# A change to a kernel

A Trainium2 kernel in raw Bass. Each change is traced through the code before it is run; then its result is given, and at the end why.

## The inputs

From the reference program:

~~~python
kernel_name = 'mk_seq_preln_d1_jaxref_r4_e22d92'
~~~

The reference program's inputs, by name, type and shape:

~~~text
L0_attn_x: float32 [4, 2048, 256]
L0_attn_mask: int32 [4, 512]
L0_attn_Wq: float32 [256, 256]
L0_attn_bq: float32 [256]
L0_attn_Wk: float32 [256, 256]
L0_attn_bk: float32 [256]
L0_attn_Wv: float32 [256, 256]
L0_attn_bv: float32 [256]
L0_attn_Wo: float32 [256, 256]
L0_attn_bo: float32 [256]
L0_ffn_router_w: float32 [8, 256]
L0_ffn_w1: float32 [8, 512, 256]
L0_ffn_b1: float32 [8, 512]
L0_ffn_w2: float32 [8, 256, 512]
L0_ffn_b2: float32 [8, 256]
~~~

## The kernel

This version passes the check below. Parts that the changes do not touch are left out, as marked.

~~~python
import math
from contextlib import ExitStack
import concourse.bass as bass
from concourse import mybir
F32, F16, BF16 = mybir.dt.float32, mybir.dt.float16, mybir.dt.bfloat16
I32, U32 = mybir.dt.int32, mybir.dt.uint32
ACT = mybir.ActivationFunctionType
ALU = mybir.AluOpType
AX = mybir.AxisListType
P = 128
B, S, D = 4, 2048, 256
H, HD = 16, 16
E, F = 8, 512
T = B * S
C = 128
STEPS = S // C
KC = D // P
VC = HD + 1
HC = H // KC
PAIRS = H // 2
STACK = 3 * 2 * HD
FC = F // P
MT = 256
CAP = T + MT
NT = (2 * T + E * (MT - 1)) // MT
DUMMY = E * CAP
ROWS = DUMMY + E * MT
ROW = D + 4
TOKEN, PROB1, PROB2, FIRST = range(D, ROW)
WS = 16.0
QS = 0.5
EPS = 1e-5
DEN_EPS = 1e-6 * QS * QS
C_IDENT, C_IOTA8, C_CAPS, C_TRI8, C_TILES = 0, 128, 136, 144, 208
C_POW, C_LN, C_PAD = 280, 284, 285
# ... lines 36 to 42 stand in the diff
    f = np.zeros((P, C_END), np.float32)
    f[:, C_IDENT:C_IDENT + P] = np.eye(P)
    f[:, C_IOTA8:C_IOTA8 + E] = np.arange(E)
    f[:, C_CAPS:C_CAPS + E] = np.arange(E) * CAP
    f[:, C_TRI8:C_TRI8 + E * E] = (np.arange(E)[:, None] >= np.arange(E)).reshape(-1)
# ... lines 48 to 51 left out
    f[:, C_TOKEN:] = p[:, None] + (C * np.arange(STEPS)[:, None] + S * np.arange(B)).reshape(-1)
    h = np.zeros((P, H_END), np.float16)
    h[:, H_TRI:H_TRI + P] = p[:, None] < p
    h[:, H_ONES:] = 1
# ... lines 56 to 62 stand in the diff
    xg_dram = nc.dram_tensor("expert_in", (ROWS, ROW), F32, kind="Internal").ap()
    x_steps = x.rearrange("(b i p) d -> i p b d", b=B, p=C)
    out_steps = out[0:T].rearrange("(b i p) d -> i p b d", b=B, p=C)
    with ExitStack() as ctx:
        def sem(name):
            return ctx.enter_context(nc.semaphore(name))
        def sb(name, shape, dt, where=ctx):
            return where.enter_context(nc.sbuf_tensor(name, shape, dt))
        def ps(name):
            return ctx.enter_context(nc.psum_tensor(name, [P, 512], F32))
        w1s = sb("w1s", [P, 2, E * KC, F], F16)
        was = sb("was", [P, 2, 4, KC, D], F16)
        cfs = sb("cfs", [P, C_END], F32)
        chs = sb("chs", [P, H_END], F16)
        cbs = sb("cbs", [P, B_END], BF16)
# ... lines 78 to 82 left out
        att = ExitStack()
# ... lines 84 to 86 left out
        vhl = sb("vhl", [P, 2, 2, B, H * VC], F16, att)
        v = sb("v", [P, 2, B, H, VC], F32, att)
        qf = sb("qf", [P, 2, 2, B * C], F32, att)
        kf = sb("kf", [P, 2, B * C], F32, att)
# ... lines 91 to 97 stand in the diff
        w1raw = sb("w1raw", [P, F], F32, att)
        xs = sb("xs", [P, B, D], F32, att)
        xr = sb("xr", [P, 2, B, D], F32, att)
# ... lines 101 to 105 left out
        st2 = sb("st2", [P, B, 6], F32, att)
        mv2 = sb("mv2", [P, B, 3], F32, att)
        ve2 = sb("ve2", [P, B], F32, att)
        rs2 = sb("rs2", [P, B], F32, att)
# ... lines 110 to 120 stand in the diff
        xn2 = sb("xn2", [P, 2, B, ROW], F32, att)
        xn2T = sb("xn2T", [P, 2, KC, C], F32, att)
        lg = sb("lg", [P, B, E], F32, att)
# ... lines 124 to 131 stand in the diff
        pos = sb("pos", [P, B, E], F32, att)
        sel = sb("sel", [P, B, 2, E], F32, att)
        cur = sb("cur", [P, 2, 2 * B], I32, att)
        tiles_f = sb("tiles_f", [P, 3, E], F32, att)
        tiles_i = sb("tiles_i", [P, E], I32, att)
# ... lines 137 to 143 stand in the diff
        first_i = spare[0:1, 512:512 + 2 * NT].bitcast(I32).rearrange("p (a t) -> p a t", a=2)
        moe = ExitStack()
        w2s = sb("w2s", [P, 2, E, FC, D], F16, moe)
        w2raw = sb("w2raw", [P, E, FC, D], F32, moe)
# ... lines 148 to 159 left out
        pF = [ps("pF0"), ps("pF1")]
        pS = [ps("pS0"), ps("pS1")]
        pO = ps("pO")
        pA = ps("pA")
# ... lines 164 to 170 stand in the diff
        route_copy = lambda c, b: xn[:, b] if c == STEPS + 1 else xn2T[:, b % 2].rearrange("p k n -> p (k n)")
        score_bank = lambda front, n: (pS + pF)[n] if not front else pS[n % 2]
        LOGITS, POS, COUNT = KC * C, KC * C + B * E, KC * C + 2 * B * E
        consts_in = sem("consts_in")
        cf_in = sem("cf_in")
# ... lines 176 to 182 stand in the diff
        ones_set = sem("ones_set")
        zero_set = sem("zero_set")
# ... lines 185 to 187 left out
        ln1_st, ln1_mv, ln1_ve, ln1_rs = sem("ln1_st"), sem("ln1_mv"), sem("ln1_ve"), sem("ln1_rs")
        ln1_sh = sem("ln1_sh")
# ... lines 190 to 208 stand in the diff
        tail_done, tail_out, tab = sem("tail_done"), sem("tail_out"), sem("tab")
        TAB = 18
        RT = 10
        def front_of(j, c):
            return 2 * j + c, j + c // 2
# ... lines 214 to 242 left out
        def tiles(engine, body, first=-2):
# ... lines 244 to 252 left out
        def feature_rows(m, par):
            return qf[:, par, m] if m < 2 else kf[:, m - 2]
        def carry_wait(engine):
            engine.sem_inc(passed[engine.engine], 1)
        block = ctx.enter_context(nc.Block())
        @block.sync
        def _(sp):
# ... lines 260 to 268 left out
            def body(j, c, front=True, back=True):
                i, _ = front_of(j, c)
                r, _ = front_of(j, c - 2)
                fr, ro, nx = front and real(j, c), real(j, c - 2), front and real(j, c + 1)
# ... lines 273 to 278 left out
                if fr:
                    par = c % 2
# ... lines 281 to 331 left out
            def load(j, c):
# ... lines 333 to 344 left out
                sp.dma_start(xg[:, c % 2], xg_dram[bass.ds(row, MT), :].rearrange("(s p) d -> p s d", p=P)).then_inc(xg_in[c % 2], 16)
            tiles(sp, load, 0)
        @block.tensor
        def _(pe):
# ... lines 349 to 355 left out
            def body(j, c, front=True, back=True):
                i, _ = front_of(j, c)
                s, _ = front_of(j, c - 1)
                r, _ = front_of(j, c - 2)
                q, _ = front_of(j, c - 3)
                fr, bk, ro, sc = front and real(j, c), back and real(j, c - 1), real(j, c - 2), real(j, c - 3)
                turn_k = front and real(j, c - 1)
                par, sp_ = c % 2, (c - 1) % 2
                first_s, first_r = c == 1, c == 2
                def x_transposes(k):
# ... lines 366 to 369 left out
                    for b in range(B):
                        mm = nc.tensor.transpose(pF[k][:, b * C:(b + 1) * C], xn[:, b, k * P:(k + 1) * P], ident)
                    mm.then_inc(xT_ps, 1)
                def project(m):
                    if m == 0:
# ... lines 375 to 388 stand in the diff
                        mm = split3(pF[n][:, (b % 2) * D:(b % 2 + 1) * D], lambda a, k: xT[:, a, k, b * C:(b + 1) * C],
                                    lambda a, k: was[:, a, 2, k], KC)
                    mm.then_inc(v_ps, 1)
                def k_rows(n):
                    if n == 0:
                        pe.wait_ge(qk_f, 4 * s + 4)
# ... lines 395 to 402 left out
                    mm.then_inc(kn_ps, 1)
                def scores(b, n):
# ... lines 405 to 409 left out
                    elif not (first_s and 4 * b + n < 2):
                        pe.wait_ge(sc_lo, g - 1 if fr or b == 0 else g - 3)
                    o = score_bank(fr, n)
                    nc.tensor.matmul(o[:], ident16, mask16, start=True, stop=False, skip_group_check=True)
                    for e in range(2):
                        pr = 2 * n + e
                        mm = nc.tensor.matmul(o[:, e * 2 * C:(e + 1) * 2 * C], kst[0:STACK, sp_, pr, b * C:(b + 1) * C],
                                              qst[0:STACK, sp_, pr, :, b * C:(b + 1) * C], start=False, stop=(e == 1),
                                              skip_group_check=True)
                    mm.then_inc(sc_ps, 1)
                def attend(b):
# ... lines 421 to 425 left out
                    if not (first_s and b == 0):
                        pe.wait_ge(at_done, g)
# ... lines 428 to 433 stand in the diff
                        for a, b_ in ((0, 0), (0, 1), (1, 0)):
                            mm = nc.tensor.matmul(pO[:, h * VC:(h + 1) * VC], ahl[:, b % 2, a, h * C:(h + 1) * C],
                                                  vhl[:, sp_, b_, b, h * VC:(h + 1) * VC], start=False,
                                                  stop=(h == H - 1 and a == 1), skip_group_check=True)
                    mm.then_inc(o_ps, 1)
# ... lines 439 to 445 left out
                def out_transpose(s, b):
                    g = 4 * s + b
                    pe.wait_ge(at_done, g + 1)
# ... lines 449 to 451 left out
                def out_project(s, b):
# ... lines 453 to 456 left out
                    split3(pA[:, D:2 * D], lambda a, k: aT[:, a, k], lambda a, k: was[:, a, 3, k], KC).then_inc(wo_ps, 1)
                def route_transpose(b):
                    g = 4 * r + b
                    pe.wait_ge(xn2_done, g + 1)
                    if b == 0 and not first_r:
                        pe.wait_ge(slot_done, r)
                    for k in range(KC):
                        mm = nc.tensor.transpose(route_bank(c, b)[:, k * C:(k + 1) * C], xn2[:, c % 2, b, k * P:(k + 1) * P], ident)
                    mm.then_inc(xn2T_ps, 1)
                def route_logits(b):
                    g = 4 * r + b
                    pe.wait_ge(xn2T_done, g + 1)
                    for k in range(KC):
# ... lines 470 to 473 left out
                def route_positions():
                    pe.wait_ge(cnt_done, q + 1)
                    o = pR[:, POS:POS + B * E]
                    nc.tensor.matmul(o, chs[:, H_TRI:H_TRI + P], cnt[:].rearrange("p b e -> p (b e)"), start=True, stop=False,
                                     skip_group_check=True)
                    for d in range(1, B):
                        nc.tensor.matmul(o[:, d * E:], chs[:, H_ONES:H_ONES + P],
                                         cnt[:, 0:B - d].rearrange("p b e -> p (b e)"), start=False, stop=False,
                                         skip_group_check=True)
# ... lines 483 to 626 left out
        def _(act):
# ... lines 628 to 642 left out
            for w in range(4):
                nc.scalar.activation(was[:, 0, w], raw.rearrange("p (w k n) -> p w k n", w=4, k=KC)[:, w], ACT.Copy,
                                     scale=WS).then_inc(wsplit_hi, 1)
            act.wait_ge(cf_in, 16)
            act.wait_ge(consts_in, CONSTS)
            def body(j, c, front=True, back=True):
                i, _ = front_of(j, c)
                s, _ = front_of(j, c - 1)
                r, _ = front_of(j, c - 2)
                q, _ = front_of(j, c - 3)
                fr, bk, ro, sc = front and real(j, c), back and real(j, c - 1), real(j, c - 2), real(j, c - 3)
                turn_k, nx = front and real(j, c - 1), front and real(j, c + 1)
                par = c % 2
                def kn_rows(n):
                    act.wait_ge(kn_ps, 2 * s + 1 + n)
                    if c >= 2:
                        act.wait_ge(u_ps, 4 * s)
                    nc.scalar.activation(kn[:, 2 * n:2 * n + 2].rearrange("p b d -> p (b d)"), pU[:], ACT.Copy).then_inc(kn_done, 1)
                def score_hi(b, n):
                    g = 16 * s + 4 * b + n
                    act.wait_ge(sc_ps, g + 1)
                    if n == 0 and not (c == 1 and b < 2):
                        act.wait_ge(o_ps, 4 * s + b - 1)
                    nc.scalar.activation(ahl[:, b % 2, 0, n * 4 * C:(n + 1) * 4 * C], score_bank(fr, n)[:], ACT.Relu).then_inc(sc_hi, 1)
                def x_hi(k):
# ... lines 668 to 670 left out
                    nc.scalar.activation(xT[:, 0, k], pF[k][:], ACT.Copy).then_inc(xT_hi, 1)
                def feature_in(m):
# ... lines 673 to 687 stand in the diff
                    if c >= 1:
                        act.wait_ge(q_out if m < 2 else k_out, 16 * i)
                    nc.scalar.activation(qkhl[:, m // 2, m % KC], feature_rows(m, par), ACT.Copy).then_inc(qk_hi, 1)
                def v_high():
                    act.wait_ge(v_done, 2 * i + 2)
                    if c >= 2:
                        act.wait_ge(o_ps, 4 * (i - 1))
                    nc.scalar.activation(vhl[:, par, 0].rearrange("p b n -> p (b n)"),
                                         v[:, par].rearrange("p b h c -> p (b h c)"), ACT.Copy).then_inc(v_hi, 1)
                def row_copy(b):
# ... lines 698 to 701 left out
                    nc.scalar.activation(route_copy(c, b), route_bank(c, b)[:, 0:KC * C],
                                         ACT.Copy).then_inc(xn2T_done, 1)
                def out_hi(s, b):
                    g = 4 * s + b
                    act.wait_ge(aT_ps, g + 1)
# ... lines 707 to 714 stand in the diff
                if bk:
                    score_hi(0, 0)
                if ro:
                    out_hi(r, 3)
                if bk:
                    score_hi(0, 1)
# ... lines 721 to 728 stand in the diff
                if fr and c >= 2:
                    w1_high()
                if fr:
                    feature_in(0)
# ... lines 733 to 743 stand in the diff
                if bk:
                    score_hi(1, 0)
                if fr:
                    qk_high(0)
                    feature_in(2)
# ... lines 749 to 754 stand in the diff
                    out_hi(s, 0)
                    score_hi(1, 2)
                    score_hi(1, 3)
                if ro:
# ... lines 759 to 784 left out
                left = c == 1 and not front
# ... lines 786 to 797 left out
            def w2_high(n):
                act.wait_ge(w2_in[n], 16)
                nc.scalar.activation(w2s[:, 0, n * W2E:(n + 1) * W2E].rearrange("p e f d -> p (e f d)"),
                                     w2raw[:, n * W2E:(n + 1) * W2E].rearrange("p e f d -> p (e f d)"), ACT.Copy,
                                     scale=WS).then_inc(w2_hi, 1)
# ... lines 803 to 805 left out
            def tile(j, c):
                t, _ = front_of(j, c)
                p1 = (c + 1) % 2
                def gelus():
                    e = act.value_load(table[0:1, 1, bass.ds(t + 1, 1)], min_val=0, max_val=E - 1)
                    if c + 1 >= 2:
                        act.wait_ge(g_lo, t)
                    for f in range(FC):
                        act.wait_ge(h_ps, 2 * t + 3 + f // 2)
                        nc.scalar.activation(g[:, p1, f], hidden[p1][f // 2][:, (f % 2) * MT:(f % 2 + 1) * MT], ACT.Gelu,
                                             bias=b1s[:, bass.ds(e * FC + f, 1)], scale=1.0 / WS).then_inc(gelu, 1)
                def rows_high():
                    act.wait_ge(gt_ps, t + 3)
                    if c + 2 >= 2:
                        act.wait_ge(h_ps, 2 * t + 2)
                    nc.scalar.activation(gT[:, c % 2, 0], rows_T[c % 2][:], ACT.Copy).then_inc(gt_hi, 1)
                if c == -1:
                    rows_high()
                if is_tile(j, c + 1):
                    gelus()
                if c != -1 and is_tile(j, c + 2):
                    rows_high()
                if is_tile(j, c + 1):
                    act.wait_ge(gelu, 4 * t + 8)
                    if c + 1 >= 2:
                        act.wait_ge(y_ps, t)
                    nc.scalar.activation(ghl[:, p1, 0].rearrange("p f n -> p (f n)"), g[:, p1].rearrange("p f n -> p (f n)"),
                                         ACT.Copy).then_inc(g_hi, 1)
# ... lines 834 to 836 left out
        def _(dve):
# ... lines 838 to 844 left out
            def norm_moments(i, st, mv, ve, sems):
                dve.wait_ge(sems[0], 4 * i + 4)
                carry_wait(dve)
                for b in range(B):
                    V.bn_aggr(mv[:, b, 0:2], st[:, b]).then_inc(sems[1], 1)
                dve.wait_ge(sems[1], 4 * i + 4)
                V.tensor_reduce(ve[:], mv[:, :, 1:3], AX.X, ALU.add).then_inc(sems[2], 1)
            def stats2(s, b):
                dve.wait_ge(x1_done, 4 * s + b + 1)
                V.bn_stats(st2[:, b], x1[:, b]).then_inc(ln2_st, 1)
# ... lines 855 to 858 left out
            def norm1_shift(i, first=False):
# ... lines 860 to 862 left out
                V.scalar_tensor_tensor(sh1[:], mv1[:, :, 0], -1.0, rs1[:], ALU.mult, ALU.mult).then_inc(ln1_sh, 1)
            def body(j, c, front=True, back=True):
                i, _ = front_of(j, c)
                s, _ = front_of(j, c - 1)
                r, rh = front_of(j, c - 2)
                q, qh = front_of(j, c - 3)
                fr, bk, ro, sc = front and real(j, c), back and real(j, c - 1), real(j, c - 2), real(j, c - 3)
                nx = front and real(j, c + 1)
                par, sp_, rp, qp = c % 2, (c - 1) % 2, c % 2, (c - 3) % 2
                def score_lo(b, n):
                    dve.wait_ge(sc_hi, 16 * s + 4 * b + n + 1)
                    cols = slice(n * 4 * C, (n + 1) * 4 * C)
                    V.scalar_tensor_tensor(ahl[:, b % 2, 1, cols], score_bank(fr, n)[:], 0.0, ahl[:, b % 2, 0, cols], ALU.max,
                                           ALU.subtract).then_inc(sc_lo, 1)
# ... lines 877 to 901 stand in the diff
                    if not (c == 1 and b < 2):
                        dve.wait_ge(state_new, g - 1)
                    V.tensor_tensor(ut[:, b % 2], pU[:, 0:KC * HC * VC], block_mask, ALU.mult).then_inc(ut_done, 1)
                def out_lo(s, b):
                    g = 4 * s + b
                    dve.wait_ge(aT_hi, g + 1)
                    V.tensor_tensor(aT[:, 1].rearrange("p k n -> p (k n)"), pA[:, 0:KC * C], aT[:, 0].rearrange("p k n -> p (k n)"),
                                    ALU.subtract).then_inc(aT_lo, 1)
                def residual(s, b, buffer):
                    g = 4 * s + b
                    dve.wait_ge(wo_ps, g + 1)
                    if b == 0:
                        dve.wait_ge(xr_done, s + 1)
                        if c >= 2:
                            dve.wait_ge(x1_out, 16 * s)
                            dve.wait_ge(xn2_done, 4 * s)
                    V.scalar_tensor_tensor(x1[:, b], pA[:, D:2 * D], 1.0 / WS, xr[:, buffer, b], ALU.mult, ALU.add).then_inc(x1_done, 1)
                    stats2(s, b)
                def values(n):
# ... lines 921 to 923 left out
                    V.scalar_tensor_tensor(v[:, par, 2 * n:2 * n + 2, :, 0:HD],
# ... lines 925 to 930 stand in the diff
                    ins.then_inc(rt, 1)
                    dve.wait_ge(rt, RT * step + links[0])
                def router():
# ... lines 934 to 936 left out
                    carry_wait(dve)
                    for b in range(B):
                        ins = V.max(mx[:, b], lg[:, b])
                    link(r, ins)
# ... lines 941 to 947 stand in the diff
                                            cfs[:, C_IOTA8:C_IOTA8 + E].unsqueeze(1).to_broadcast([P, 2 * B, E]),
                                            ixf[:].rearrange("p b t -> p (b t)").unsqueeze(2).to_broadcast([P, 2 * B, E]), ALU.is_equal))
                    V.tensor_tensor(cnt[:], oh[:, :, 0], oh[:, :, 1], ALU.add).then_inc(cnt_done, 1)
                def row_data():
# ... lines 952 to 962 stand in the diff
                        dve.wait_ge(base_set, 1)
                    link(q, V.tensor_tensor(pos[:], pR[:, POS:POS + B * E].rearrange("p (b e) -> p b e", b=B),
                                            base[:].unsqueeze(1).to_broadcast([P, B, E]), ALU.add))
                    link(q, V.tensor_tensor(sel[:], oh[:], pos[:].unsqueeze(2).to_broadcast([P, B, 2, E]), ALU.mult))
                    if c >= 5:
                        dve.wait_ge(scat_out[qp], 128 * qh)
                    with nc.allow_low_precision("whole numbers below 2**24"):
# ... lines 970 to 979 stand in the diff
                if c == 0:
# ... lines 981 to 992 left out
                    score_lo(0, 2)
# ... lines 994 to 1004 stand in the diff
                    row_data()
                if bk:
# ... lines 1007 to 1038 stand in the diff
                    state_part(1)
                if nx:
# ... lines 1041 to 1062 left out
                if fr:
                    values(1)
                if bk:
# ... lines 1066 to 1073 stand in the diff
                if c == 0:
                    V.tensor_copy(dummy_token[:], cfs[:, C_PAD + 2:C_PAD + PADS]).then_inc(pads_set, 1)
                    for n in range(2):
                        V.tensor_copy(pads[:, n, TOKEN:TOKEN + 1], cfs[:, C_PAD + n:C_PAD + n + 1]).then_inc(pads_set, 1)
            norm1_stats(0)
            norm_moments(0, st1, mv1, ve1, (ln1_st, ln1_mv, ln1_ve))
            norm1_shift(0, first=True)
            dve.wait_ge(cf_in, 16)
# ... lines 1082 to 1088 stand in the diff
                V.scalar_tensor_tensor(was[:, 1, w], raw[:, w], WS, was[:, 0, w], ALU.mult, ALU.subtract).then_inc(wsplit_lo, 1)
            attention_weight(0)
            V.memset(pads[:].rearrange("p s d -> p (s d)"), 0.0)
            def w2_low(n):
                dve.wait_ge(w2_hi, n + 1)
                lot = lambda x: x.rearrange("p e f d -> p (e f d)")
                V.scalar_tensor_tensor(lot(w2s[:, 1, n * W2E:(n + 1) * W2E]), lot(w2raw[:, n * W2E:(n + 1) * W2E]), WS,
                                       lot(w2s[:, 0, n * W2E:(n + 1) * W2E]), ALU.mult, ALU.subtract).then_inc(w2_lo, 1)
# ... lines 1097 to 1129 left out
            def tile(j, c):
                t, th = front_of(j, c)
                if is_tile(j, c + 2):
                    dve.wait_ge(gt_hi, t + 3)
                    V.tensor_tensor(gT[:, c % 2, 1], rows_T[c % 2][:], gT[:, c % 2, 0], ALU.subtract).then_inc(gt_lo, 1)
                if is_tile(j, c + 1):
                    p1 = (c + 1) % 2
                    dve.wait_ge(g_hi, t + 2)
                    V.tensor_tensor(ghl[:, p1, 1].rearrange("p f n -> p (f n)"), g[:, p1].rearrange("p f n -> p (f n)"),
                                    ghl[:, p1, 0].rearrange("p f n -> p (f n)"), ALU.subtract).then_inc(g_lo, 1)
                if is_tile(j, c + 2):
                    mine = tile_expert[:, bass.ds(t + 2, 1)]
                    dve.wait_ge(xg_in[c % 2], 16 * (j + (c + 2) // 2 + 1))
                    if c + 2 >= 1:
                        dve.wait_ge(meta, t + 2)
                    V.scalar_tensor_tensor(either[:, 0], xg[:, c % 2, :, FIRST], mine, xg[:, c % 2, :, PROB1], ALU.is_equal,
                                           ALU.mult).then_inc(which, 1)
                    V.scalar_tensor_tensor(either[:, 1], xg[:, c % 2, :, FIRST], mine, xg[:, c % 2, :, PROB2], ALU.not_equal,
                                           ALU.mult).then_inc(which, 1)
                    V.tensor_copy(row_token[:, bass.ds(t + 2, 1)].rearrange("p t s -> p (t s)"), xg[:, c % 2, :, TOKEN])
                    dve.wait_ge(which, 2 * t + 6)
                    V.tensor_tensor(row_prob[:, bass.ds(t + 2, 1)].rearrange("p t s -> p (t s)"), either[:, 0], either[:, 1],
                                    ALU.add).then_inc(meta, 1)
                if is_tile(j, c):
                    e = dve.value_load(table[0:1, 1, bass.ds(t, 1)], min_val=0, max_val=E - 1)
                    dve.wait_ge(y_ps, t + 1)
                    if c == 0:
                        dve.wait_ge(b2_in, 16)
                    if c >= 2:
                        dve.wait_ge(added[c % 2], ADDED0 + 32 * (j + c // 2))
                    V.scalar_tensor_tensor(yt[:, c % 2], y_bank[c % 2][:].rearrange("p (s d) -> p s d", s=2), 1.0 / WS,
                                           b2s[:, bass.ds(e, 1)].to_broadcast([P, 2, D]), ALU.mult, ALU.add).then_inc(y_biased, 1)
                    dve.wait_ge(y_biased, t + 1)
                    for s in range(MT // P):
                        weight = row_prob[:, bass.ds(t, 1), s:s + 1].rearrange("p t s -> p (t s)")
                        V.tensor_scalar(yt[:, c % 2, s], yt[:, c % 2, s], weight, None, ALU.mult).then_inc(y_done, 1)
            tiles(dve, tile)
        @block.gpsimd
        def _(pool):
            G = nc.gpsimd
            pool.wait_ge(cf_in, 16)
            def rstd(i, ve, rs, made, done):
                pool.wait_ge(made, i + 1)
                G.tensor_tensor(rs[:], ve[:], cfs[:, C_POW:C_POW + B], ALU.pow).then_inc(done, 1)
            def add_bo(i, c):
                pool.wait_ge(xr_in, 16 * i + 16)
                G.tensor_tensor(xr[:, c % 2], xr[:, c % 2], bos[:].unsqueeze(1).to_broadcast([P, B, D]), ALU.add).then_inc(xr_done, 1)
# ... lines 1177 to 1195 stand in the diff
                def state_add(b):
                    g = 4 * s + b
                    pool.wait_ge(ut_done, g + 1)
                    pool.wait_ge(o_ps, g + 1)
                    sb_ = state[:, b].rearrange("p k n -> p (k n)")
                    G.tensor_tensor(sb_, sb_, ut[:, b % 2], ALU.add).then_inc(state_new, 1)
                def scatter(b):
                    if b == 0:
                        pool.wait_ge(slot_done, q + 1)
                        carry_wait(pool)
                    for t in range(2):
                        G.indirect_dma_start(xg_dram, bass.IndirectOffsetOnAxis(ap=cur[:, qp, 2 * b + t:2 * b + t + 1], axis=0),
                                             xn2[:, qp, b], None).then_inc(scat_out[qp], 16)
                def v_low():
                    pool.wait_ge(v_hi, i + 1)
                    G.tensor_tensor(vhl[:, par, 1].rearrange("p b n -> p (b n)"), v[:, par].rearrange("p b h c -> p (b h c)"),
# ... lines 1212 to 1233 stand in the diff
                    rstd(i + 1, ve1, rs1, ln1_ve, ln1_rs)
                if sc:
# ... lines 1236 to 1246 left out
                if sc:
# ... lines 1248 to 1253 stand in the diff
                    pool.wait_ge(pads_set, 3)
                    for n in range(2):
                        G.dma_start(out[T + n * P:T + (n + 1) * P], pads[:, n, 0:D]).then_inc(added[n], ADDED0)
            rstd(0, ve1, rs1, ln1_ve, ln1_rs)
            for hf in range(2):
                G.memset(qst[:, hf].bitcast(F32).rearrange("p a b c -> p (a b c)"), 0.0).then_inc(qst_zero, 1)
            pool.wait_ge(consts_in, CONSTS)
            iterations(pool, body)
            def tile(j, c):
                t, _ = front_of(j, c)
                if not is_tile(j, c):
                    return
                even = pool.value_load(settled[0:1, 0, bass.ds(t, 1)], min_val=ADDED0, max_val=ADDED0 + 16 * (NT + 1))
                odd = pool.value_load(settled[0:1, 1, bass.ds(t, 1)], min_val=ADDED0, max_val=ADDED0 + 16 * (NT + 1))
                if c == 0:
                    pool.wait_ge(x1_out, 16 * STEPS)
                    pool.wait_ge(pads_out, 16 * (E + 1))
                    pool.wait_ge(spare_out, 16 * E)
                elif c >= 2:
                    pool.wait_ge(added[c % 2], ADDED0 + 32 * (j + c // 2))
                pool.wait_ge(meta, t + 1)
                G.tensor_copy(to_token[:, c % 2], row_token[:, bass.ds(t, 1)].rearrange("p t s -> p (t s)")).then_inc(token_copy, 1)
                pool.wait_ge(added[0], even)
                pool.wait_ge(added[1], odd)
                pool.wait_ge(token_copy, t + 1)
                pool.wait_ge(y_done, 2 * t + 2)
                carry_wait(pool)
                for s in range(MT // P):
                    G.indirect_dma_start(out, bass.IndirectOffsetOnAxis(ap=to_token[:, c % 2, s:s + 1], axis=0), yt[:, c % 2, s],
                                         None, compute_op=ALU.add).then_inc(added[c % 2], 16)
# ... lines 1284 to 1317 left out
~~~

## The check

Each version is built for the chip and then run in the instruction-level simulator with its race detector on. The run must end, and the outputs must be finite and agree with the reference within bounds. A version can fail by a data race, a semaphore race, a deadlock, NaN or inf, wrong values, a read of memory that it has not written, or a refusal by the build. The simulator fills memory that was never written with NaN and refuses most reads of bytes that still belong to an earlier tile.

## Change 1, to the kernel above

~~~diff
--- before.py
+++ after.py
@@ -36,7 +36,9 @@
 PADS = 2 * (E + 1)
 C_TOKEN, C_END = C_PAD + PADS, C_PAD + PADS + STEPS * B
 H_TRI, H_ONES, H_END = 0, 128, 256
-B_IDENT, B_MASK, B_BLOCK, B_END = 0, P, P + C, P + C + KC * HC * VC
+B_IDENT, B_MASK, B_BLOCK = 0, P, P + C
+B_ONES = B_BLOCK + KC * HC * VC
+B_EPS, B_END = B_ONES + P, B_ONES + P + H
 def constants():
     import numpy as np
     p = np.arange(P)
@@ -56,7 +58,12 @@
     b = np.zeros((P, B_END), np.float32)
     b[:, B_IDENT:B_IDENT + P] = np.eye(P)
     b[:, B_MASK:B_MASK + C] = np.where(p[:, None] <= p, 0.0, -1e30)
-    b[:, B_BLOCK:] = np.tile(np.repeat(p[:, None] // HD == np.arange(HC), VC, axis=1), (1, KC))
+    b[:, B_BLOCK:B_ONES] = np.tile(np.repeat(p[:, None] // HD == np.arange(HC), VC, axis=1), (1, KC))
+    b[:, B_ONES:B_EPS] = 1
+    left = np.float32(DEN_EPS)
+    for n in range(3):
+        b[n, B_EPS:] = np.float32(left.astype(mybir.dt.np(BF16)))
+        left = np.float32(left - b[n, B_EPS])
     return f, h, b
 def build(nc, x, wqkvo, bqk, bv, bo, rw, w1, b1, w2, b2, cf, ch, cb, out):
     qk_dram = nc.dram_tensor("qk_parts", (2, 2, 4, P, B * C), F16, kind="Internal").ap()
@@ -91,7 +98,7 @@
         qkhl = sb("qkhl", [P, 2, 2 * KC, B * C], F16, att)
         bqks = sb("bqks", [P, 4], F32, att)
         negb = sb("negb", [P, 4], F32, att)
-        linb = sb("linb", [P, 4], F32, att)
+        oneb = sb("oneb", [P, 4], F32, att)
         bvs = sb("bvs", [P, D], F32, att)
         bos = sb("bos", [P, D], F32, att)
         rws = sb("rws", [P, KC, E], F32, att)
@@ -110,11 +117,10 @@
         xn = sb("xn", [P, B, D], F32, att)
         xT = sb("xT", [P, 2, KC, B * C], F16, att)
         et = sb("et", [P, 2, B * C], F32, att)
-        lt = sb("lt", [P, 2, B * C], F32, att)
         kn = sb("kn", [P, B, D], F32, att)
         state = sb("state", [P, B, KC, HC * VC], F32, att)
         ut = sb("ut", [P, 2, KC * HC * VC], F32, att)
-        rden = sb("rden", [P, 2, H], F32, att)
+        rden = sb("rden", [P, H], F32, att)
         at = sb("at", [P, D], F32, att)
         aT = sb("aT", [P, 2, KC, C], F16, att)
         x1 = sb("x1", [P, B, D], F32, att)
@@ -124,8 +130,8 @@
         mx = sb("mx", [P, B, 8], F32, att)
         ix = sb("ix", [P, B, 8], U32, att)
         ixf = sb("ixf", [P, B, 2], F32, att)
-        pd = sb("pd", [P, 3, B], F32, att)
-        one_exp = sb("one_exp", [P, B, 2], F32, att)
+        one_sum = sb("one_sum", [P, B], F32, att)
+        one_exp = sb("one_exp", [P, B, 3], F32, att)
         oh = sb("oh", [P, B, 2, E], F32, att)
         cnt = sb("cnt", [P, B, E], F16, att)
         base = sb("base", [P, E], F32, att)
@@ -137,7 +143,7 @@
         tails_i = sb("tails_i", [1, E], I32, att)
         att.close()
         past = et[:].rearrange("p a n -> p (a n)")[:, 0:NT * E].rearrange("p (t e) -> p t e", e=E)
-        past_tiles = lt[:].rearrange("p a n -> p (a n)")[:, 0:NT * E].rearrange("p (t e) -> p t e", e=E)
+        past_tiles = xr[:].rearrange("p a b d -> p (a b d)")[:, 0:NT * E].rearrange("p (t e) -> p t e", e=E)
         spare = xn[:].rearrange("p b d -> p (b d)")
         upto = spare[:, 0:E * E].rearrange("p (a b) -> p a b", a=E)
         tj = spare[:, E * E:E * E + 4 * NT].rearrange("p (a t) -> p a t", a=4)
@@ -164,7 +170,7 @@
         pU = ps("pU")
         pR = ps("pR")
         ident = cfs[:, C_IDENT:C_IDENT + P]
-        block_mask = cbs[:, B_BLOCK:B_END]
+        block_mask = cbs[:, B_BLOCK:B_ONES]
         ident16 = cbs[:, B_IDENT:B_IDENT + P]
         mask16 = cbs[:, B_MASK:B_MASK + C].unsqueeze(1).to_broadcast([P, 4, C])
         route_bank = lambda c, b: [pR, pS[0], pS[1], pF[0]][b] if c == STEPS + 1 else pR
@@ -176,7 +182,7 @@
         CONSTS = 16 * 7
         passed = {nc.vector.engine: sem("passed_dve"), nc.gpsimd.engine: sem("passed_pool")}
         raw_in = sem("raw_in")
-        w1_in, w1_hi, w1_lo = sem("w1_in"), sem("w1_hi"), sem("w1_lo")
+        w1_in, w1_scaled, w1_hi, w1_lo = sem("w1_in"), sem("w1_scaled"), sem("w1_hi"), sem("w1_lo")
         wsplit_hi = sem("wsplit_hi")
         wsplit_lo = sem("wsplit_lo")
         bias_prep = sem("bias_prep")
@@ -190,19 +196,19 @@
         ln2_st, ln2_mv, ln2_ve, ln2_rs = sem("ln2_st"), sem("ln2_mv"), sem("ln2_ve"), sem("ln2_rs")
         xn_done, xr_in, xr_done = sem("xn_done"), sem("xr_in"), sem("xr_done")
         xT_ps, xT_hi, xT_lo = sem("xT_ps"), sem("xT_hi"), sem("xT_lo")
-        qk_ps, qk_neg, qk_lin, qk_f = sem("qk_ps"), sem("qk_neg"), sem("qk_lin"), sem("qk_f")
+        qk_ps, qk_neg, qk_line, qk_exp, qk_f = sem("qk_ps"), sem("qk_neg"), sem("qk_line"), sem("qk_exp"), sem("qk_f")
         qk_hi, qk_lo, q_out, k_out = sem("qk_hi"), sem("qk_lo"), sem("q_out"), sem("k_out")
         stack_in = [sem("stack_in0"), sem("stack_in1")]
         v_ps, v_done, v_hi, v_lo = sem("v_ps"), sem("v_done"), sem("v_hi"), sem("v_lo")
         kn_ps, kn_done = sem("kn_ps"), sem("kn_done")
         sc_ps, sc_hi, sc_lo = sem("sc_ps"), sem("sc_hi"), sem("sc_lo")
-        o_ps, den_add, den_rec, at_done = sem("o_ps"), sem("den_add"), sem("den_rec"), sem("at_done")
+        o_ps, den_rec, at_done = sem("o_ps"), sem("den_rec"), sem("at_done")
         u_ps, ut_done, state_new = sem("u_ps"), sem("ut_done"), sem("state_new")
         aT_ps, aT_hi, aT_lo, wo_ps = sem("aT_ps"), sem("aT_hi"), sem("aT_lo"), sem("wo_ps")
         x1_done, x1_out = sem("x1_done"), sem("x1_out")
         xn2_done, xn2T_ps, xn2T_done, lg_ps = sem("xn2_done"), sem("xn2T_ps"), sem("xn2T_done"), sem("lg_ps")
         rt = sem("rt")
-        top_gap, top_exp = sem("top_gap"), sem("top_exp")
+        top_exp = sem("top_exp")
         cnt_done, pos_ps = sem("cnt_done"), sem("pos_ps")
         slot_done, base_set = sem("slot_done"), sem("base_set")
         scat_out = [sem("scat_out0"), sem("scat_out1")]
@@ -375,14 +381,14 @@
                         pe.wait_ge(xT_lo, 2 * i + 1)
                         pe.wait_ge(xT_hi, 2 * i + 2)
                     if m >= 2:
-                        pe.wait_ge(qk_lin, 4 * i + m - 1)
+                        pe.wait_ge(qk_f, 4 * i + m - 1)
                     w, k0 = m // 2, (m % 2) * P
                     if c == 0 and m % 2 == 0:
                         pe.wait_ge(wsplit_lo, w + 1)
                     split3(pF[m % 2][:], lambda a, k: was[:, a, w, k, k0:k0 + P], lambda a, k: xT[:, a, k], KC,
                            ((0, 0), (1, 0), (0, 1)), (xT_lo, 2 * i + 2) if m == 0 else None).then_inc(qk_ps, 1)
                 def values(n):
-                    pe.wait_ge(qk_lin, 4 * i + 3 + n)
+                    pe.wait_ge(qk_f, 4 * i + 3 + n)
                     if c == 0 and n == 0:
                         pe.wait_ge(wsplit_lo, 4)
                     for b in (2 * n, 2 * n + 1):
@@ -428,6 +434,8 @@
                     for k in range(KC):
                         nc.tensor.matmul(pO[:, k * HC * VC:(k + 1) * HC * VC], qf[:, sp_, k, b * C:(b + 1) * C], state[:, b, k],
                                          start=(k == 0), stop=False, skip_group_check=True)
+                    dens = pO[:, 0:H * VC].rearrange("p (h c) -> p h c", c=VC)[:, :, HD]
+                    nc.tensor.matmul(dens, cbs[:, B_ONES:B_EPS], cbs[:, B_EPS:B_END], start=False, stop=False, skip_group_check=True)
                     pe.wait_ge(sc_lo, 4 * g + 4)
                     pe.wait_ge(v_lo, s + 1)
                     for h in range(H):
@@ -673,15 +681,17 @@
                     act.wait_ge(qk_ps, 4 * i + m + 1)
                     if not (c == 0 and m < 2):
                         act.wait_ge(qk_f, 4 * i + m - 1)
-                    e_, l_ = et[:, m % 2], lt[:, m % 2]
-                    nc.scalar.activation(e_, pF[m % 2][:], ACT.Relu, bias=negb[:, m:m + 1], scale=-1.0 / WS).then_inc(qk_neg, 1)
-                    nc.scalar.activation(l_, pF[m % 2][:], ACT.Relu, bias=linb[:, m:m + 1], scale=QS / WS).then_inc(qk_lin, 1)
+                    nc.scalar.activation(et[:, m % 2], pF[m % 2][:], ACT.Relu, bias=negb[:, m:m + 1], scale=-1.0 / WS).then_inc(qk_neg, 1)
+                def feature_line(m):
+                    act.wait_ge(qk_neg, 4 * i + m + 1)
+                    nc.scalar.activation(pF[m % 2][:], pF[m % 2][:], ACT.Identity, bias=oneb[:, m:m + 1], scale=QS / WS).then_inc(qk_line, 1)
                 def feature_exp(m):
                     e_ = et[:, m % 2]
-                    act.wait_ge(qk_neg, 8 * i + 2 * m + 1)
-                    nc.scalar.activation(e_, e_, ACT.Exp, bias=cfs[:, C_LN:C_LN + 1], scale=-1.0).then_inc(qk_neg, 1)
+                    act.wait_ge(qk_neg, 4 * i + m + 1)
+                    nc.scalar.activation(e_, e_, ACT.Exp, bias=cfs[:, C_LN:C_LN + 1], scale=-1.0).then_inc(qk_exp, 1)
                 def feature(m):
                     feature_in(m)
+                    feature_line(m)
                     feature_exp(m)
                 def qk_high(m):
                     act.wait_ge(qk_f, 4 * i + m + 1)
@@ -707,8 +717,9 @@
                     nc.scalar.activation(aT[:, 0].rearrange("p k n -> p (k n)"), pA[:, 0:KC * C], ACT.Copy).then_inc(aT_hi, 1)
                 def w1_high():
                     act.wait_ge(w1_in, 16 * i + 16)
-                    nc.scalar.activation(w1s[:, 0, bass.ds(i, 1)].rearrange("p i f -> p (i f)"), w1raw[:], ACT.Copy,
-                                         scale=WS).then_inc(w1_hi, 1)
+                    nc.scalar.activation(w1raw[:], w1raw[:], ACT.Copy, scale=WS).then_inc(w1_scaled, 1)
+                    act.wait_ge(w1_scaled, i + 1)
+                    nc.scalar.activation(w1s[:, 0, bass.ds(i, 1)].rearrange("p i f -> p (i f)"), w1raw[:], ACT.Copy).then_inc(w1_hi, 1)
                 if fr:
                     x_hi(0)
                     x_hi(1)
@@ -721,8 +732,9 @@
                 if turn_k:
                     kn_rows(0)
                 if sc:
-                    act.wait_ge(top_gap, q + 1)
-                    nc.scalar.activation(one_exp[:, :, 1], pd[:, 0], ACT.Exp).then_inc(top_exp, 1)
+                    act.wait_ge(rt, RT * q + 2)
+                    for b in range(B):
+                        nc.scalar.activation(one_exp[:, b, 1:2], mx[:, b, 0:1], ACT.Exp, bias=mx[:, b, 1:2], scale=-1.0).then_inc(top_exp, 1)
                 if c == STEPS + 1:
                     w2_high(0)
                     w2_high(1)
@@ -733,11 +745,13 @@
                 if bk:
                     score_hi(0, 2)
                 if fr:
+                    feature_line(0)
                     feature_exp(0)
                     feature_in(1)
                 if bk:
                     score_hi(0, 3)
                 if fr:
+                    feature_line(1)
                     feature_exp(1)
                 if turn_k:
                     kn_rows(1)
@@ -749,6 +763,7 @@
                 if bk:
                     score_hi(1, 1)
                 if fr:
+                    feature_line(2)
                     feature_exp(2)
                     qk_high(1)
                 if bk:
@@ -877,25 +892,25 @@
                 def x_lo(k):
                     dve.wait_ge(xT_hi, 2 * i + k + 1)
                     V.tensor_tensor(xT[:, 1, k], pF[k][:], xT[:, 0, k], ALU.subtract).then_inc(xT_lo, 1)
-                def norm2_apply(b):
-                    if b == 0:
-                        dve.wait_ge(ln2_rs, r + 1)
-                        if c >= 4:
-                            dve.wait_ge(scat_out[rp], 128 * rh)
-                    V.scalar_tensor_tensor(xn2[:, rp, b, 0:D], x1[:, b], mv2[:, b, 0:1], rs2[:, b:b + 1].to_broadcast([P, D]),
-                                           ALU.subtract, ALU.mult).then_inc(xn2_done, 1)
+                def feature(m):
+                    dve.wait_ge(qk_line, 4 * i + m + 1)
+                    dve.wait_ge(qk_exp, 4 * i + m + 1)
+                    if c >= 2 and m == 0:
+                        dve.wait_ge(o_ps, 4 * (i - 1))
+                    if c >= 1 and m == 2:
+                        dve.wait_ge(kn_ps, 2 * i)
+                        dve.wait_ge(qk_lo, 4 * i)
+                    V.tensor_tensor(feature_rows(m, par), pF[m % 2][:], et[:, m % 2], ALU.max).then_inc(qk_f, 1)
                 def attention(b):
                     g = 4 * s + b
                     dve.wait_ge(o_ps, g + 1)
                     o = pO[:, 0:H * VC].rearrange("p (h c) -> p h c", c=VC)
-                    V.tensor_scalar(rden[:, 0], o[:, :, HD], DEN_EPS, None, ALU.add).then_inc(den_add, 1)
-                    dve.wait_ge(den_add, g + 1)
-                    V.reciprocal(rden[:, 1], rden[:, 0]).then_inc(den_rec, 1)
+                    V.reciprocal(rden[:], o[:, :, HD]).then_inc(den_rec, 1)
                     dve.wait_ge(den_rec, g + 1)
                     if not (c == 1 and b == 0):
                         dve.wait_ge(aT_ps, g)
                     V.tensor_tensor(at[:].rearrange("p (h c) -> p h c", c=HD), o[:, :, 0:HD],
-                                    rden[:, 1].unsqueeze(2).to_broadcast([P, H, HD]), ALU.mult).then_inc(at_done, 1)
+                                    rden[:].unsqueeze(2).to_broadcast([P, H, HD]), ALU.mult).then_inc(at_done, 1)
                 def state_part(b):
                     g = 4 * s + b
                     dve.wait_ge(u_ps, g + 1)
@@ -925,6 +940,10 @@
                                            pF[n][:].rearrange("p (b h c) -> p b h c", b=2, h=H), 1.0 / WS,
                                            bvs[:].rearrange("p (h c) -> p h c", h=H).unsqueeze(1).to_broadcast([P, 2, H, HD]),
                                            ALU.mult, ALU.add).then_inc(v_done, 1)
+                def norm2_moments():
+                    if c >= 3:
+                        dve.wait_ge(xn2_done, 4 * r)
+                    norm_moments(r, st2, mv2, ve2, (ln2_st, ln2_mv, ln2_ve))
                 links = [0]
                 def link(step, ins):
                     links[0] = links[0] % RT + 1
@@ -941,7 +960,6 @@
                     carry_wait(dve)
                     for b in range(B):
                         ins = V.max_index(ix[:, b], mx[:, b], lg[:, b])
-                    V.scalar_tensor_tensor(pd[:, 0], mx[:, :, 1], 1.0, mx[:, :, 0], ALU.mult, ALU.subtract).then_inc(top_gap, 1)
                     link(r, ins)
                     link(r, V.tensor_reduce(ixf[:], ix[:, :, 0:2].unsqueeze(3), AX.X, ALU.add))
                     link(r, V.tensor_tensor(oh[:].rearrange("p b t e -> p (b t) e"),
@@ -952,11 +970,11 @@
                     links[0] = 5
                     V.tensor_reduce(xn2[:, qp, :, TOKEN], cfs[:, bass.ds(q * B + C_TOKEN, B)].unsqueeze(2), AX.X, ALU.add)
                     V.tensor_reduce(xn2[:, qp, :, FIRST], ixf[:, :, 0:1], AX.X, ALU.add)
-                    dve.wait_ge(top_exp, q + 1)
-                    link(q, V.tensor_reduce(pd[:, 1], one_exp[:], AX.X, ALU.add))
-                    link(q, V.reciprocal(pd[:, 2], pd[:, 1]))
-                    V.tensor_reduce(xn2[:, qp, :, PROB1], pd[:, 2].unsqueeze(2), AX.X, ALU.add)
-                    V.scalar_tensor_tensor(xn2[:, qp, :, PROB2], pd[:, 2], 1.0, one_exp[:, :, 1], ALU.mult, ALU.mult)
+                    dve.wait_ge(top_exp, 4 * q + 4)
+                    link(q, V.tensor_reduce(one_sum[:], one_exp[:, :, 0:2], AX.X, ALU.add))
+                    link(q, V.reciprocal(one_exp[:, :, 2], one_sum[:]))
+                    V.tensor_reduce(xn2[:, qp, :, PROB1], one_exp[:, :, 2:3], AX.X, ALU.add)
+                    V.tensor_reduce(xn2[:, qp, :, PROB2], one_exp[:, :, 1:3], AX.X, ALU.mult)
                 def router_slots():
                     dve.wait_ge(pos_ps, q + 1)
                     if c == 3:
@@ -970,10 +988,6 @@
                         V.tensor_reduce(cur[:, qp], sel[:].rearrange("p b t e -> p (b t) e"), AX.X, ALU.add).then_inc(slot_done, 1)
                     link(q, V.tensor_tensor(base[:], pR[:, COUNT:COUNT + E], base[:], ALU.add))
                     assert links[0] == RT, links
-                def w1_low():
-                    dve.wait_ge(w1_hi, i + 1)
-                    V.scalar_tensor_tensor(w1s[:, 1, bass.ds(i, 1)].rearrange("p i f -> p (i f)"), w1raw[:], WS,
-                                           w1s[:, 0, bass.ds(i, 1)].rearrange("p i f -> p (i f)"), ALU.mult, ALU.subtract).then_inc(w1_lo, 1)
                 if fr:
                     x_lo(0)
                     x_lo(1)
@@ -994,11 +1008,15 @@
                 if ro:
                     residual(r, 3, c % 2)
                 if ro and c != STEPS:
-                    norm_moments(r, st2, mv2, ve2, (ln2_st, ln2_mv, ln2_ve))
+                    norm2_moments()
+                if fr:
+                    feature(0)
                 if bk:
                     score_lo(0, 3)
                 if sc and c != STEPS:
                     router_slots()
+                if fr:
+                    feature(1)
                 if bk:
                     score_lo(1, 0)
                 if c == STEPS:
@@ -1007,32 +1025,25 @@
                     attention(0)
                     state_part(0)
                 if c == STEPS:
-                    norm_moments(r, st2, mv2, ve2, (ln2_st, ln2_mv, ln2_ve))
+                    norm2_moments()
                     score_lo(1, 1)
                     out_lo(s, 0)
                     score_lo(1, 2)
                     score_lo(1, 3)
                     router_slots()
-                    for b in range(B):
-                        norm2_apply(b)
                 else:
                     if bk:
                         score_lo(1, 1)
-                    if ro:
-                        norm2_apply(0)
-                        norm2_apply(1)
+                    if fr:
+                        feature(2)
                     if bk:
                         out_lo(s, 0)
                         score_lo(1, 2)
-                    if ro:
-                        norm2_apply(2)
-                        norm2_apply(3)
-                    if bk:
                         score_lo(1, 3)
                 if bk:
                     residual(s, 0, sp_)
-                if fr and c >= 2:
-                    w1_low()
+                if fr:
+                    feature(3)
                 if bk:
                     score_lo(2, 0)
                     attention(1)
@@ -1066,8 +1077,6 @@
                     out_lo(s, 2)
                 if ro:
                     router()
-                if c == 0 or c == 1 and not front:
-                    w1_low()
                 if bk:
                     attention(3)
                     state_part(3)
@@ -1082,7 +1091,7 @@
             dve.wait_ge(consts_in, CONSTS)
             V.tensor_copy(base[:], cfs[:, C_CAPS:C_CAPS + E]).then_inc(base_set, 1)
             V.tensor_scalar(negb[:], bqks[:], -1.0, None, ALU.mult).then_inc(bias_prep, 1)
-            V.tensor_scalar(linb[:], bqks[:], QS, None, ALU.mult).then_inc(bias_prep, 1)
+            V.tensor_scalar(oneb[:], bqks[:], 1.0, QS, ALU.add, ALU.mult).then_inc(bias_prep, 1)
             raw = kst[:].bitcast(F32).rearrange("p a b c -> p (a b c)")[:, 0:4 * KC * D].rearrange("p (w k n) -> p w k n", w=4, k=KC)
             def attention_weight(w):
                 dve.wait_ge(wsplit_hi, w + 1)
@@ -1177,19 +1186,23 @@
             def body(j, c, front=True, back=True):
                 i, _ = front_of(j, c)
                 s, _ = front_of(j, c - 1)
-                r, _ = front_of(j, c - 2)
+                r, rh = front_of(j, c - 2)
                 q, qh = front_of(j, c - 3)
                 fr, bk, ro, sc = front and real(j, c), back and real(j, c - 1), real(j, c - 2), real(j, c - 3)
                 nx = front and real(j, c + 1)
                 par, sp_, qp = c % 2, (c - 1) % 2, (c - 3) % 2
-                def feature(m):
-                    pool.wait_ge(qk_neg, 8 * i + 2 * m + 2)
-                    pool.wait_ge(qk_lin, 4 * i + m + 1)
-                    if c >= 2 and m == 0:
-                        pool.wait_ge(o_ps, 4 * (i - 1))
-                    if c >= 1 and m == 2:
-                        pool.wait_ge(kn_ps, 2 * i)
-                    G.tensor_tensor(feature_rows(m, par), et[:, m % 2], lt[:, m % 2], ALU.add).then_inc(qk_f, 1)
+                def norm2_apply(b):
+                    if b == 0:
+                        pool.wait_ge(ln2_rs, r + 1)
+                        if c >= 4:
+                            pool.wait_ge(scat_out[c % 2], 128 * rh)
+                        carry_wait(pool)
+                    G.tensor_scalar(xn2[:, c % 2, b, 0:D], x1[:, b], mv2[:, b, 0:1], rs2[:, b:b + 1], ALU.subtract,
+                                    ALU.mult).then_inc(xn2_done, 1)
+                def w1_low():
+                    pool.wait_ge(w1_hi, i + 1)
+                    G.tensor_tensor(w1s[:, 1, bass.ds(i, 1)].rearrange("p i f -> p (i f)"), w1raw[:],
+                                    w1s[:, 0, bass.ds(i, 1)].rearrange("p i f -> p (i f)"), ALU.subtract).then_inc(w1_lo, 1)
                 def low(m):
                     pool.wait_ge(qk_hi, 4 * i + m + 1)
                     G.tensor_tensor(qkhl[:, m // 2, KC + m % KC], feature_rows(m, par), qkhl[:, m // 2, m % KC], ALU.subtract).then_inc(qk_lo, 1)
@@ -1212,22 +1225,26 @@
                                     vhl[:, par, 0].rearrange("p b n -> p (b n)"), ALU.subtract).then_inc(v_lo, 1)
                 if nx and c < 2:
                     rstd(i + 1, ve1, rs1, ln1_ve, ln1_rs)
-                if fr:
-                    feature(0)
+                if fr and c >= 2:
+                    w1_low()
                 if ro:
                     rstd(r, ve2, rs2, ln2_ve, ln2_rs)
                 if fr:
-                    feature(1)
                     low(0)
-                    feature(2)
+                if ro:
+                    norm2_apply(0)
+                    norm2_apply(1)
+                if fr:
                     low(1)
+                if ro:
+                    norm2_apply(2)
+                    norm2_apply(3)
                 if c == 1 and not front:
                     add_bo(0, 0)
                     add_bo(1, 1)
                 if bk:
                     state_add(0)
                 if fr:
-                    feature(3)
                     low(2)
                     low(3)
                 if nx and c >= 2:
@@ -1248,6 +1265,8 @@
                     scatter(3)
                 if fr and c != 1 or c == 1 and not front:
                     v_low()
+                if c == 0 or c == 1 and not front:
+                    w1_low()
                 if bk:
                     state_add(3)
                 if c == 2:
~~~

### Trace

1. The hunks, in order.
   - Constants: `B_ONES`, `B_EPS` widen `cbs`; `b` gains a ones block and three bf16 pieces of `DEN_EPS`.
   - SBUF: `oneb` for `linb`, `lt` gone, `rden` [P,H], `pd` replaced by `one_sum`, `one_exp` [P,B,3]. `past_tiles` moves to `xr`; `block_mask` ends at `B_ONES`.
   - Semaphores: `w1_scaled`, `qk_line`, `qk_exp` come; `qk_lin`, `den_add`, `top_gap` go.
   - PE: `project` and `values` wait on `qk_f`; `attend` adds a matmul into strided `pO`.
   - ACT: `feature_line` rewrites `pF` in place; `w1_high` has two steps; the router exp becomes four instructions.
   - DVE: gains `feature`, `norm2_moments`; loses `norm2_apply`, `w1_low`; new router reductions and `oneb`.
   - Pool: loses `feature`; gains `norm2_apply`, `w1_low`.

2. Constants. KC*HC*VC = 2*8*17 = 272, so `B_BLOCK:B_ONES` is exactly the old mask. `B_ONES:B_EPS` is 128 wide, `B_EPS:B_END` 16 wide. Rows 0..2 of the last block hold pieces of 2.5e-7 and the others zero, so ones.T @ eps gives about 2.5e-7 on every output partition. The DRAM shape and the load are left out.

3. Does the new matmul keep the `pO` sums? `start=(k == 0)` clears the bank's bits and writes columns 0..135; k=1 finds clear bits and overwrites 136..271. `dens` then names columns 16, 33, ..., 271: 16 fp32 columns, all with bits set, so it adds. The PSUM page of the Trainium skill gives this per-column behaviour and says a strided output sets bits only on its addressed columns. The later head matmuls keep `start=False`. The sum holds.

4. `rden` single. `reciprocal` of g+1 overwrites what the multiply of g reads. DVE first waits `o_ps` g+2, and `attend` of that group waited `at_done` g+1, which the multiply raises. The read after write is covered by `dve.wait_ge(den_rec, g + 1)`.

5. Feature arithmetic. `et` = relu(-x), then exp(-et + ln QS) = QS*exp(min(x,0)). The line is QS*(x+1), with `oneb` = (b+1)*QS. For x>0 the max is QS*(x+1), the old sum; for x<=0, exp(x) >= x+1, so it is the exponential. Values agree.

6. Feature hazards on ACT. `feature_in(m)` raises `qk_neg` to 4i+m+1, and both `feature_line` and `feature_exp` wait for that. The in-place PSUM write is fp32, legal for ScalarE. Step i=5, m=2: `feature_in` waits `qk_f` 21, which is feature(0) of step 5, the last reader of `et[0]` and `pF[0]`. For m=0 it waits `qk_f` 19, feature(2) of step 4. `project(2)` waits the same 21, and `values(n)` waits 4i+3+n, feature(2+n). So neither PE nor ACT touches bank `pF[n]` while DVE reads it: no collision here.

7. DVE `feature` has one PSUM and one SBUF input, and waits both `qk_line` and `qk_exp`. Writing `qf[par]` at m=0 waits `o_ps` 4(i-1): all steps through i-2 have attended. The old Pool `low` is ordered through the stack loads that scores need, although the SP lines are left out. `kf` has one buffer: m=2 waits `kn_ps` 2i (both PE turns of step i-1) and `qk_lo` 4i. The latter is new and needed, since `low` is no longer on the writer's engine; it also implies ACT's `qk_hi`.

8. `norm2_apply` on Pool. Operands are SBUF fp32 with two [P,1] scalars, so no PSUM. It waits `ln2_rs` r+1; `x1` and `mv2` follow through `ln2_ve`. Can DVE overwrite `mv2` early? `norm2_moments` at c=3, r=1 waits `xn2_done` 4; at c=17, r=15, it waits 60. `rs2` is rewritten by `rstd` only after that chain. `x1[:,0]` is rewritten in `residual(s,0)` after `xn2_done` 4s: at c=2 the value is 4, step 0 complete. Closed.

9. A wait moved with the block: `scat_out[...] >= 128*rh` used to protect DVE's later writes of TOKEN, FIRST and PROB columns. Is `row_data` now unordered with the scatter of q-2? Body c-1 calls `residual(c-2,0)`, which waits `xn2_done` 4(c-2), including the apply of q, which followed that wait. At c=18 no such residual stands in body 17, but `router()` for step 15 depends on `lg`, hence on `xn2T_ps`, which PE raised after waiting `xn2_done` of step 15. Both routes carry the scatter completion. PE's own reads of the old `xn2` buffer precede `slot_done`, hence the scatter.

10. Router. Does `RT * q + 2` mean max is finished? `row_data` sets `links[0] = 5`; counting back, oh is 5, ixf 4, max_index 3, max 2, so one link stands in the left-out lines. Two is max. exp(-mx0 + mx1) is the old exp of the gap. `top_exp` gets four per step and DVE waits 4q+4 before `router()` rewrites `mx`. ACT's next write of `one_exp[:,:,1]` waits for `rt` of a router that comes after the last row_data on DVE's FIFO. `one_sum` and the reciprocal are linked 6 and 7; then pos 8, sel 9, base 10, satisfying the assert. PROB2 is a product over columns 1:3, exp times reciprocal. Column 0 must be one; its memset is among the left-out lines, and an fp32 product reduction meets no low-precision check.

11. `w1`. The in-place scale waits `w1_in`, the fp16 copy waits `w1_scaled` i+1, and Pool waits `w1_hi` i+1. WS=16 is exact, so the residual equals the old one. Calls go i=0 at c=0, i=1 at c=1 without front, then each c>=2: counts match. The reload's wait is in SP lines not shown.

12. `past_tiles` needs 71*8 = 568 floats; `xr` has 2048. Do the moe tensors reach it? `xr` is allocated before `et`, behind `xs` and `w1raw`. The full total cannot be formed, and nothing printed shows an overlap. Not all of its writers are shown; DVE's `residual(15,3)` is the last printed `xr` reader.

13. Cycles. Pool: `low(0)` needs ACT `qk_high(0)`, which needs DVE `feature(0)`, after `norm2_moments`; that needs only the previous body's applies. `low(1)` needs `qk_high(1)`, after `feature_exp(2)`, which needs `project(2)` and thus `feature(0)`. DVE `residual(s,0)` waits for Pool's fourth apply, behind `low(1)`, whose `feature(1)` DVE already issued. `feature(3)` follows `residual(s,0)`, which needs `out_lo(s,0)`, already issued. Pool `w1_low` at the head needs ACT up to `w1_high`, which needs items from the previous body and this body's early transposes and early scores. PE's body order is left out; the printed waits form no cycle.

14. Weighing. No fault was found. The riskiest new access is DVE's write of `kf` beside Pool's `low`, closed by `dve.wait_ge(qk_lo, 4 * i)`; next are the moved scatter wait and the hidden PE order. The forecast is a pass, with the remaining doubt on left-out lines.

Verdict before the run: it passes the check (chance of passing: 81 in 100).

### Result

The version failed with a data race.

~~~text
PsumBankConflict: PSUM bank conflict (core 0): PE WRITE(pR) and the earlier DVE READ(pR) both use PSUM bank 7, partitions 0-31, and nothing orders them: the earlier instruction is DVE instruction #1300 and engine PE is only synchronized with DVE instructions through #1299.
Prior Instruction I-9168 : DVE TensorTensor out=[dt.float32@base_set:[[8, 128], [1, 8]]] in=[dt.float32@pR_set+320:[[512, 128], [1, 8]], dt.float32@base_set:[[8, 128], [1, 8]]] op=AluOpType.add  update:S[rt]++1
Current Instruction I-4228 :  PE Matmult wait:S[slot_done]>=14 out=[dt.float32@pR_set:[[512, 128], [1, 128]]] in=[dt.float32@cfs_set:[[367, 128], [1, 128]], dt.float32@xn2_set:[[2080, 128], [1, 128]]] start_tensor_calc=True stop_tensor_calc=True is_transpose=True tile_size=(128, 128) tile_position=(0, 0) 
~~~

## Trying a fix

PE's wait for `slot_done` 14 is `route_transpose(0)` with r = 14, so c = 16. `router_slots` for q = 13 raises that count on the reduction into `cur`; only afterwards does DVE add `pR[:, COUNT:COUNT + E]` to `base`, the message's read at offset 320, DVE #1300. PE knows DVE through #1299 only. Before the change `norm2_apply` followed `router_slots` on DVE, so PE's `xn2_done` wait also covered the add; moving it to Pool removed that cover. Body 17 has the same order. The add is link 10 and raises `rt` to 10 * 13 + 10 = 140 = `RT * r`. A repair must order PE after it. Waiting there on PE guards every body's first overwrite of `pR` and leaves `norm2_apply` on Pool.

~~~diff
--- before.py
+++ after.py
@@ -469,4 +469,5 @@
                     if b == 0 and not first_r:
                         pe.wait_ge(slot_done, r)
+                        pe.wait_ge(rt, RT * r)
                     for k in range(KC):
                         mm = nc.tensor.transpose(route_bank(c, b)[:, k * C:(k + 1) * C], xn2[:, c % 2, b, k * P:(k + 1) * P], ident)
~~~

`RT * r` is reached only by the `base` addition, the last reader of the old `pR`. DVE needs nothing new from PE between `slot_done` and that addition, so no cycle forms. The next `rt` increment comes from `router()` of step r, which needs logits made after this wait, so it cannot race with it. The doubt lies after step 14: left-out loads and the relocated `past_tiles` may have relied on the old engine order. Chance of passing: 77 in 100.

The patched version passed the check.

The pass confirms that ordering PE after the tenth link removes the conflict, and no second fault showed; the patched version was not run on a chip. It is a cure: it gives up only the overlap of that transpose with the `base` addition. "guards every body's first overwrite of `pR`" is false: `route_positions` writes it earlier in a body, and c = 2 skips the wait. Raising `slot_done` after the addition should also serve (not run).

## Why change 1 failed

The deciding rule is on the PSUM page of the Trainium skill: two engines may not touch one bank and quadrant at once, even at disjoint columns. Before the change, DVE's own queue order put the addition ahead of the instruction whose count PE awaits. If the accesses overlap, a chip raises `PSUM_COLLISION` and the read may be wrong (not run).

The trace in hindsight. Steps 8 and 9 examined the moved `norm2_apply`, but only for `x1`, `mv2`, `rs2`, `xn2` and the `scat_out` wait. Neither asked what else `xn2_done` had told its waiters about DVE. Step 9 came close with "PE's own reads of the old `xn2` buffer precede `slot_done`", but it did not ask what DVE still reads after it raises that count. Step 6 checked banks only for `pF`, and no step visited `pR`, although step 10 counted "base 10" as the last link.

The printed code gave the warning: `route_transpose` had just the two waits, and the DVE listing puts `norm2_moments()` before `router_slots()`, so Pool's `xn2_done` does not imply the addition. PE's body order is left out; that no earlier wait of PE covers the addition either comes from the message. Step 14's forecast of a pass falls with this.

To carry over. When the instruction that raises a semaphore moves to another engine, list every waiter on it and what the old engine's queue position implied. Check what the waiter then reads or writes against the other engines' conflicting accesses, in PSUM by bank and quadrant, and include accesses issued after the instruction that raises a "done" semaphore.
